# Slot-to-token table layout, its loading and on-chip derivation, and retimed routing and first-expert steps in the MoE token-shift kernel

A Trainium2 kernel in raw Bass, reviewed for correctness before it was run.

## The reference

~~~python
import numpy as np
import jax
import jax.numpy as jnp
def _softmax(x, axis=-1):
    return jax.nn.softmax(x, axis=axis)
def _gelu(x):
    return jax.nn.gelu(x, approximate=True)
def _silu(x):
    return jax.nn.silu(x)
def _sigmoid(x):
    return jax.nn.sigmoid(x)
def _layernorm(x, axis=-1, eps=1e-05):
    m = jnp.mean(x, axis=axis, keepdims=True)
    v = jnp.var(x, axis=axis, keepdims=True)
    return (x - m) / jnp.sqrt(v + eps)
def _scatter_add(tgt, idx, src, axis=0):
    return tgt.at[idx].add(src)
def _segment_sum(src, seg, n):
    return jax.ops.segment_sum(src, seg, n)
kernel_name = 'mk_cond_resid_d1_seqx_r2_3a38c0'
def setup_inputs(seed: int=0):
    np.random.seed(seed)
    _w = jnp.asarray
    def _rec_inputs():
        import jax
        import jax.numpy as jnp
        _rk = jax.random.key(seed)
        x = -0.0003929 + 0.9999 * jax.random.normal(jax.random.fold_in(_rk, 1), (8, 1024, 512), jnp.float32)
        _lenS = 1024 - jax.random.randint(jax.random.fold_in(_rk, 7), (8,), 0, max(1, 1024 // 4) + 1, jnp.int32)
        _lenS2 = 1024 - jax.random.randint(jax.random.fold_in(_rk, 8), (8,), 0, max(1, 1024 // 4) + 1, jnp.int32)
        itok_BxS_2_50255 = jax.random.randint(jax.random.fold_in(_rk, 11), (8, 1024), 2, 25128, jnp.int32)
        cond_1024 = -0.00920427 + 1.00102 * jax.random.normal(jax.random.fold_in(_rk, 12), (8, 512), jnp.float32)
        return (x, itok_BxS_2_50255, cond_1024)
    x, itok_BxS_2_50255, cond_1024 = _rec_inputs()
    def _L0_cond_setup():
        import jax, jax.numpy as jnp
        import numpy as np
        HASH_PRIME = 5099
        MIN_CAPACITY = 4
        key = jax.random.key(seed)
        ks = jax.random.split(key, 8)
        B, T, D, F, E = (8, 1024, 512, 1024, 16)
        return {'x': jax.random.normal(ks[0], (B, T, D), dtype=jnp.float32), 'token_ids': jax.random.randint(ks[1], (B, T), 0, 50257, dtype=jnp.int32), 'shift_state': jax.random.normal(ks[2], (B, D), dtype=jnp.float32), 'time_maa_k': jax.random.uniform(ks[3], (D,), dtype=jnp.float32), 'time_maa_r': jax.random.uniform(ks[4], (D,), dtype=jnp.float32), 'w_recept': jax.random.normal(ks[5], (D, D), dtype=jnp.float32) * 0.02, 'w_key': jax.random.normal(ks[6], (E, D, F), dtype=jnp.float32) * 0.02, 'w_value': jax.random.normal(ks[7], (E, F, D), dtype=jnp.float32) * 0.02}
    _L0_cond_all = _L0_cond_setup()
    _L0_cond_in = {k: v for k, v in _L0_cond_all.items() if k in ('time_maa_k', 'time_maa_r', 'w_recept', 'w_key', 'w_value')}
    del _L0_cond_all
    return {'x': x, 'itok_BxS_2_50255': itok_BxS_2_50255, 'cond_1024': cond_1024, 'L0_cond_time_maa_k': _L0_cond_in['time_maa_k'], 'L0_cond_time_maa_r': _L0_cond_in['time_maa_r'], 'L0_cond_w_recept': _L0_cond_in['w_recept'], 'L0_cond_w_key': _L0_cond_in['w_key'], 'L0_cond_w_value': _L0_cond_in['w_value']}
def reference(x, itok_BxS_2_50255, cond_1024, L0_cond_time_maa_k, L0_cond_time_maa_r, L0_cond_w_recept, L0_cond_w_key, L0_cond_w_value):
    import jax
    import jax.numpy as jnp
    def _L0_cond_ref(x, token_ids, shift_state, time_maa_k, time_maa_r, w_recept, w_key, w_value):
        import jax, jax.numpy as jnp
        import numpy as np
        HASH_PRIME = 5099
        MIN_CAPACITY = 4
        B, T, D = x.shape
        E = w_key.shape[0]
        N = B * T
        C = max(MIN_CAPACITY, N // E)
        xprev = jnp.concatenate([shift_state[:, None, :], x[:, :-1]], axis=1)
        dxprev = xprev - x
        xk = x + dxprev * time_maa_k
        xr = x + dxprev * time_maa_r
        e_idx = token_ids.reshape(N).astype(jnp.int32) * HASH_PRIME % E
        onehot = (e_idx[:, None] == jnp.arange(E, dtype=jnp.int32)[None, :]).astype(jnp.int32)
        pos = jnp.take_along_axis(jnp.cumsum(onehot, axis=0), e_idx[:, None], axis=1)[:, 0] - 1
        keep = pos < C
        slot = jnp.where(keep, e_idx * C + pos, E * C)
        xk_flat = xk.reshape(N, D)
        buf = jnp.zeros((E * C + 1, D), dtype=x.dtype).at[slot].set(xk_flat)
        expert_in = buf[:E * C].reshape(E, C, D)
        h = jnp.square(jax.nn.relu(jnp.einsum('ecd,edf->ecf', expert_in, w_key)))
        expert_out = jnp.einsum('ecf,efd->ecd', h, w_value)
        out_pad = jnp.concatenate([expert_out.reshape(E * C, D), jnp.zeros((1, D), dtype=x.dtype)], axis=0)
        y = out_pad[slot].reshape(B, T, D)
        r = jax.nn.sigmoid(jnp.einsum('btd,ed->bte', xr, w_recept))
        return r * y
    x = x + _L0_cond_ref(x, itok_BxS_2_50255, cond_1024, L0_cond_time_maa_k, L0_cond_time_maa_r, L0_cond_w_recept, L0_cond_w_key, L0_cond_w_value)
    return x
_drawn_inputs = setup_inputs
def setup_inputs(seed=0):
    import zlib
    import numpy as np
    out = dict(_drawn_inputs(seed))
    spreads = {}
    factors = {'cond_1024': 8.0, 'L0_cond_time_maa_r': 8.0, 'L0_cond_w_recept': 6.101}
    for name, (base, spread) in spreads.items():
        noise = np.random.default_rng([zlib.crc32(name.encode()), seed]).standard_normal(out[name].shape)
        drawn = base * np.exp(spread * noise) if base else spread * noise
        out[name] = jnp.asarray(drawn.astype(out[name].dtype))
    for name, factor in factors.items():
        out[name] = (out[name] * factor).astype(out[name].dtype)
    return out
~~~

## The kernel before

This version passed the check below.

Parts that the change does not touch are left out, as marked.

~~~python
import math
from contextlib import ExitStack
import concourse.bass as bass
from concourse import mybir
F32 = mybir.dt.float32
F32R = mybir.dt.float32r
BF16 = mybir.dt.bfloat16
I32 = mybir.dt.int32
ALU = mybir.AluOpType
ACT = mybir.ActivationFunctionType
AX_X = mybir.AxisListType.X
HASH_PRIME = 5099
P = 128
RAW_SLOTS = 3
H_SLOTS = 3
X_SLOTS = 3
BLOCK = 32
MIX_SLOTS = 5
WARM = 9
R_BANKS = 7
HALF = 256
def moe_token_shift(nc, x, pairs, xs_t, ids, maa_k, maa_r, w_recept_t, w_key, w_value, out, gates):
    B, T = ids.shape
    E, D, F = w_key.shape
    N = B * T
    C = N // E
    J = N // P
    ST = C // P
    A = N // P
    G = N // C
    Q = P // BLOCK
    DQ = D // Q
    SB = C // BLOCK
    GB = T // C
    KD, KF = D // P, F // P
    assert E & (E - 1) == 0 and E * C == N and T & (T - 1) == 0 and T % J == 0 and T % C == 0
    assert D == 512 and F == 2 * D and ST == KD == Q == 4 and KF == 8 and G == 16
    assert DQ == KD * BLOCK
    unhash = pow(HASH_PRIME, -1, E)
    CHUNK = F
    FPC = CHUNK // D
    NCH = KD + KF // FPC
    N_CONST = 6
    PE_COUNT, PE_DROP = 7, 13
    DVE_ROUTE = (1, 3, 4, 5, 7, 8, 9, 10, 12, 13, 15, 16, 19, 52)
    FIRST_XK = (56, 57, 58, 59, 60, 61, 62, 63)
    FIRST_KEY = (46, 49, 52, 55)
    FIRST_TILE = (0, 1, 1, 1, 1, 2, 3)
    LATE_TILES = 6
    with ExitStack() as ctx:
        def sb(name, shape, dt):
            return ctx.enter_context(nc.sbuf_tensor(name, shape, dt))
        def psum(name):
            return ctx.enter_context(nc.psum_tensor(name, [P, 512], F32))
        def sem(name):
            return ctx.enter_context(nc.semaphore(name))
        maar = sb("maar", [P, KD], F32)
        keep_r = sb("keep_r", [P, KD], F32)
        warm = sb("warm", [P, 512], BF16)
        maak = sb("maak", [P, KD], F32)
        sigmoid_table = sb("sigmoid_table", [P, 1], F32)
        tok_id = sb("tok_id", [P, J], I32)
        place = sb("place", [P, J], I32)
        tok_q = sb("tok_q", [P, Q * A], I32)
        lane_i = sb("lane_i", [P, 1], I32)
        quarter_i = sb("quarter_i", [P, 1], I32)
        quarter = sb("quarter", [P, 1], F32)
        mask = sb("mask", [P, A], F32)
        row_tok = sb("row_tok", [P, A], I32)
        row_pair = sb("row_pair", [P, E * SB], I32)
        raw = sb("raw", [P, RAW_SLOTS, CHUNK], F32)
        gate = sb("gate", [P, ST, D], F32)
        phase1_words = []
        with ExitStack() as phase1:
            def p1(name, shape, dt=F32):
                phase1_words.append(math.prod(shape[1:]))
                return phase1.enter_context(nc.sbuf_tensor(name, shape, dt))
            xT = p1("xT", [P, X_SLOTS, KD, 1 + C])
            wr_raw = p1("wr_raw", [P, KD, D])
            wr_hi = p1("wr_hi", [P, KD, D], F32R)
            wr_lo = p1("wr_lo", [P, KD, D], F32R)
            mix = p1("mix", [P, MIX_SLOTS, C])
            xr_hi = p1("xr_hi", [P, 2, KD, C], F32R)
            xr_lo = p1("xr_lo", [P, 2, KD, C], F32R)
        pair_odd = sb("pair_odd", [P, SB, 2 * DQ], F32)
        wv_hi = sb("wv_hi", [P, KF, D], F32R)
        wv_lo = sb("wv_lo", [P, KF, D], F32R)
        hid = sb("hid", [P, H_SLOTS, C], F32)
        h_hi = sb("h_hi", [P, KF, C], F32R)
        h_lo = sb("h_lo", [P, KF, C], F32R)
        sb("phase1_rest", [P, sum(phase1_words) - 4 * KF * C - H_SLOTS * C - SB * 2 * DQ], F32)
        with ExitStack() as routing:
            def rt(name, shape, dt=F32):
                return routing.enter_context(nc.sbuf_tensor(name, shape, dt))
            residue = rt("residue", [P, E], I32)
# ... lines 96 to 104 left out
            wide = {name: rt(name, [P, J], dt) for name, dt in (
                ("id_i", I32), ("id_low", I32), ("id_low_b", BF16), ("e_i", I32), ("e_f", F32),
                ("slot_keep", F32), ("within", F32), ("keep", F32), ("drop", F32), ("drop_cum", F32),
                ("drop_rank", F32), ("slot_drop", F32), ("slot_i", I32),
                ("b_i", I32), ("a_i", I32), ("ones_j", F32))}
            slot_base = rt("slot_base", [P, E])
            off = rt("off", [P, E])
# ... lines 112 to 132 left out
        slot_tok = nc.dram_tensor("slot_tok", (N, 1), I32, kind="Internal").ap()
# ... lines 134 to 140 left out
        s_mix_half = sem("s_mix_half")
        s_maak = sem("s_maak")
        s_wrec = [sem(f"s_wrec{k}") for k in range(KD)]
        s_raw = [sem(f"s_raw{i}") for i in range(RAW_SLOTS)]
# ... lines 145 to 158 left out
        s_place = sem("s_place")
        s_row_tok = sem("s_row_tok")
        s_put = [sem(f"s_put{i}") for i in range(4)]
        s_tok = sem("s_tok")
        s_rows = sem("s_rows")
        s_wrhi = sem("s_wrhi")
        s_wrlo = sem("s_wrlo")
# ... lines 166 to 202 left out
        def _(sp):
# ... lines 204 to 238 left out
            for k in range(KD):
                load_group(1, k)
            sp.dma_start(maak[:, :], maa_k[:, :]).then_inc(s_maak, 16)
            for n in range(RAW_SLOTS):
                load_weight(n)
# ... lines 244 to 258 left out
        def _(pool):
# ... lines 260 to 262 left out
            pool.wait_ge(s_maar, 16)
            pool.tensor_scalar(keep_r[:, :], maar[:, :], -1.0, 1.0, ALU.mult, ALU.add).then_inc(s_keep, 1)
            pool.memset(segment[:, :, :], 1.0).then_inc(s_zero, 1)
            pool.wait_ge(s_zero, 1)
            pool.memset(segment[:, :, 0:1], 0.0).then_inc(s_table, 1)
            pool.memset(tri[:, :], 1.0).then_inc(s_zero, 1)
            pool.memset(ones[:, :], 1.0).then_inc(s_const, 1)
            pool.wait_ge(s_zero, 2)
            pool.affine_select(out=tri[:, :], in_=tri[:, :], compare_op=ALU.is_gt, fill=0.0,
                               base=0, pattern=[[1, P]], channel_multiplier=-1).then_inc(s_const, 1)
            pool.iota(slot_base[:, :], [[C, E]], base=-1, channel_multiplier=0,
                      **small_ints).then_inc(s_const, 1)
            pool.memset(wide["ones_j"][:, :], 1.0).then_inc(s_const, 1)
            pool.iota(lane_i[:, :], [[0, 1]], base=0, channel_multiplier=1).then_inc(s_const, 1)
            pool.iota(slot_pos[:, :], [[P, ST]], base=0, channel_multiplier=1,
                      **small_ints).then_inc(s_const, 1)
            pool.iota(tok_id[:, :], [[1, J]], base=0, channel_multiplier=J).then_inc(s_zero, 1)
            def gather(table, e, t, rows, dst, s):
                a = e * ST + t
                pool.indirect_dma_start(dst, None, table,
                                        bass.IndirectOffsetOnAxis(rows[:, a:a + 1], 0)).then_inc(s, 16)
            def gather_cur(e, t):
                if e > 0:
                    pool.wait_ge(s_scat[t], 16 * e)
                gather(x, e, t, row_tok, xrow[:, t, :], s_cur[t])
            def gather_gate(e, t):
                if e > 0:
                    pool.wait_ge(s_res, (e - 1) * ST + t + 1)
                gather(gates, e, t, row_tok, gate[:, t, :], s_gat[t])
            def gather_pairs(e):
                if e == 2:
                    pool.wait_ge(s_first_block, 4 * KD)
                elif e > 2:
                    pool.wait_ge(s_block, 2 * KD * (e - 2))
                for i in range(SB):
                    a = e * SB + i
                    pool.indirect_dma_start(pair[e % 2][:, i, :], None, pairs,
                                            bass.IndirectOffsetOnAxis(row_pair[:, a:a + 1], 0)).then_inc(
                                                s_pair[e % 2] if e > 0 else s_pair_first[2 * i // SB], 16)
            def scatter(e, t):
                a = e * ST + t
                pool.wait_ge(s_res, e * ST + t + 1)
                pool.indirect_dma_start(out, bass.IndirectOffsetOnAxis(row_tok[:, a:a + 1], 0),
                                        xrow[:, t, :], None).then_inc(s_scat[t], 16)
            pool.wait_ge(s_zero, 3)
            pool.wait_ge(s_place, 1)
            for j in range(J):
                pool.indirect_dma_start(slot_tok, bass.IndirectOffsetOnAxis(place[:, j:j + 1], 0),
                                        tok_id[:, j:j + 1], None).then_inc(s_put[j % 4], 16)
            for i in range(4):
                pool.wait_ge(s_put[i], 16 * J // 4)
            for q in range(Q):
                lanes = slice(q * BLOCK, (q + 1) * BLOCK)
                pool.dma_start(tok_q[lanes, :].rearrange("r (b a) -> r b a", b=Q),
                               slot_tok.rearrange("(b r a) o -> r b (a o)", b=Q, r=BLOCK)).then_inc(s_tok, 16)
            pool.dma_start(row_tok[:, :], slot_tok.rearrange("(p a) o -> p (a o)", p=P)).then_inc(s_row_tok, 16)
            pool.wait_ge(s_rows, 1)
            gather_pairs(0)
            pool.wait_ge(s_row_tok, 16)
            for t in range(ST):
                gather_cur(0, t)
            await_mixed(pool, G * KD - 1)
            gather_pairs(1)
            for t in range(ST):
                pool.wait_ge(s_store[t], 16 * G)
            for t in range(ST):
                gather_gate(0, t)
            for e in range(E):
                if e + 2 < E:
                    gather_pairs(e + 2)
                for t in range(ST):
                    scatter(e, t)
                    if e + 1 < E:
                        gather_gate(e + 1, t)
                        if t > 0:
                            gather_cur(e + 1, t - 1)
                if e + 1 < E:
                    gather_cur(e + 1, ST - 1)
                if e + 2 == E:
                    pool.drain()
        def weight_dst(n, key, value):
            c = n % NCH
            return key[:, c, :] if c < KD else value[:, (c - KD) * FPC:(c - KD + 1) * FPC, :].rearrange(
                "p i d -> p (i d)")
        @block.scalar
        def _(act):
            def base_xr(n):
                g, k = divmod(n, KD)
                act.wait_ge(s_x[g % X_SLOTS][k], 16 * (g // X_SLOTS + 1))
                if g == 0:
                    act.wait_ge(s_keep, 1)
                if n >= MIX_SLOTS:
                    act.wait_ge(s_rlo, n - MIX_SLOTS + 1)
                act.activation(mix[:, n % MIX_SLOTS, :], xT[:, g % X_SLOTS, k, 1:1 + C], ACT.Copy,
                               scale=keep_r[:, k:k + 1]).then_inc(s_base, 1)
            def split_xr(g, k):
                n = g * KD + k
                await_mixed(act, n)
                if g >= 2:
                    if k < KD - 1:
                        act.wait_ge(s_chunk, (KD - 1) * (g - 2) + k + 1)
                    else:
                        act.wait_ge(s_R, ST * (g - 1))
                act.copy(xr_hi[:, g % 2, k, :], mix[:, n % MIX_SLOTS, :]).then_inc(s_rhi, 1)
            def sigmoids(g, tiles):
                for t in tiles:
# ... lines 369 to 372 left out
            def split_weight(n):
                e, c = divmod(n, NCH)
                act.wait_ge(s_raw[n % RAW_SLOTS], 16 * (n // RAW_SLOTS + 1))
                if n == 0:
                    act.wait_ge(s_place, 1)
                if e > 0 and c == 0:
                    act.wait_ge(s_U, KF * e)
                if e > 0 and c == KD:
                    act.wait_ge(s_D, ST * e)
                act.copy(weight_dst(n, wk_hi, wv_hi), raw[:, n % RAW_SLOTS, :]).then_inc(s_whi, 1)
            def split_first_xk(i):
                half, k = divmod(i, KD)
                cols = slice(half * HALF, (half + 1) * HALF)
                act.wait_ge(s_first_xk, i + 1)
                act.copy(xk_hi[:, k, cols], prev_t[:, k % 2, cols]).then_inc(s_first_xhi, 1)
            def split_xk(e, k):
                act.wait_ge(s_xk, (e - 1) * KD + k + 1)
                act.wait_ge(s_U, KF * e)
                act.copy(xk_hi[:, k, :], prev_t[:, k % 2, :]).then_inc(s_xhi, 1)
            def relu(n):
                act.wait_ge(s_U, n + 1)
                if n >= H_SLOTS:
                    act.wait_ge(s_hlo, n - H_SLOTS + 1)
                act.activation(hid[:, n % H_SLOTS, :], acc[n % 4][:, :], ACT.Relu).then_inc(s_relu, 1)
            def split_hidden(n):
                act.wait_ge(s_sq, n + 1)
                act.copy(h_hi[:, n % KF, :], hid[:, n % H_SLOTS, :]).then_inc(s_hhi, 1)
            def split_w_recept(k):
                act.wait_ge(s_wrec[k], 16)
                act.copy(wr_hi[:, k, :], wr_raw[:, k, :]).then_inc(s_wrhi, 1)
            act.dma_start(maar[:, :], maa_r[:, :]).then_inc(s_maar, 16)
            act.dma_start(wr_raw[:, 0, 0:HALF], w_recept_t[0:P, 0:HALF]).then_inc(s_wr_half, 16)
            act.wait_ge(s_warm, 1)
            act.activation(sigmoid_table[:, :], warm[:, 0:1], ACT.Sigmoid)
            act.wait_ge(s_wr_half, 16)
            act.copy(wr_hi[:, 0, 0:HALF], wr_raw[:, 0, 0:HALF])
            act.wait_ge(s_wrec[0], 16)
            act.copy(wr_hi[:, 0, HALF:D], wr_raw[:, 0, HALF:D]).then_inc(s_wrhi, 1)
            halves = (slice(0, HALF), slice(HALF, C))
            for i, h in enumerate(halves):
                act.wait_ge(s_mix_half, i + 1)
                act.copy(xr_hi[:, 0, 0, h], mix[:, 0, h]).then_inc(s_rhi, 1)
            act.wait_ge(s_x[0][1], 16)
            act.wait_ge(s_keep, 1)
            for h in halves:
                act.activation(mix[:, 1, h], xT[:, 0, 1, 1 + h.start:1 + h.stop], ACT.Copy,
                               scale=keep_r[:, 1:2]).then_inc(s_base_half, 1)
            split_w_recept(1)
            for i, h in enumerate(halves):
                act.wait_ge(s_mix_half, 3 + i)
                act.copy(xr_hi[:, 0, 1, h], mix[:, 1, h]).then_inc(s_rhi, 1)
            base_xr(2)
            for k in range(2, KD):
                split_w_recept(k)
                split_xr(0, k)
                base_xr(k + 1)
            for g in range(G):
                for k in range(KD):
                    if g + 1 < G:
                        if (g + 1) * KD + k + 1 < G * KD:
                            base_xr((g + 1) * KD + k + 1)
                        split_xr(g + 1, k)
                    if g * KD + k in FIRST_KEY:
                        split_weight(FIRST_KEY.index(g * KD + k))
                    if g * KD + k in FIRST_XK:
                        split_first_xk(FIRST_XK.index(g * KD + k))
                    if k == FIRST_TILE[min(g, len(FIRST_TILE) - 1)]:
                        sigmoids(g, (0,))
                    if g < LATE_TILES and k == FIRST_TILE[g] + 1:
                        sigmoids(g, (1, 2, 3))
                    elif g > LATE_TILES and k == 0:
                        sigmoids(g - 1, (1, 2, 3))
            sigmoids(G - 1, (1, 2, 3))
            for e in range(E):
                for m in range(KF):
                    n = e * KF + m
                    relu(n)
                    if m > 0:
                        split_hidden(n - 1)
                    if m < NCH - KD:
                        split_weight(e * NCH + KD + m)
                split_hidden(n)
                if e + 1 < E:
                    w = (e + 1) * NCH
                    for k in range(KD):
                        split_weight(w + k)
                        split_xk(e + 1, k)
        @block.vector
        def _(dve):
            steps = [0]
            v = {name: t[:, :] for name, t in wide.items()}
            def step(ins, read_next=True):
                steps[0] += 1
                ins.then_inc(s_route, 1)
                if read_next:
                    dve.wait_ge(s_route, steps[0])
            def over_j(w):
                return w[:, :].unsqueeze(2).to_broadcast([P, w.shape[1], J])
            def over(w, n):
                return w.unsqueeze(1).to_broadcast([P, n, w.shape[1]])
            by_token = prod[:, :, :].rearrange("p e j -> p (e j)").rearrange("p (j e) -> p j e", e=E)
            def residues():
                dve.wait_ge(s_table, 1)
                step(dve.tensor_scalar(residue[:, :], residue[:, :], E - 1, None, ALU.bitwise_and))
                step(dve.tensor_copy(residue_b[:, :], residue[:, :]), False)
            def routing():
                dve.wait_ge(s_ids, 16)
                step(dve.tensor_scalar(v["id_low"], v["id_i"], E - 1, None, ALU.bitwise_and))
                step(dve.tensor_copy(v["id_low_b"], v["id_low"]))
                step(dve.tensor_tensor(onehot[:, :, :], over(v["id_low_b"], E), over_j(residue_b),
                                       ALU.is_equal))
                yield
                dve.wait_ge(s_table, 2)
                dve.wait_ge(s_const, N_CONST)
                step(dve.tensor_tensor_scan(cum[:, :, :].rearrange("p e j -> p (e j)"),
                                            segment[:, :, :].rearrange("p e j -> p (e j)"),
                                            onehot[:, :, :].rearrange("p e j -> p (e j)"), 0.0,
                                            ALU.mult, ALU.add))
                dve.tensor_copy(totals[:, :], cum[:, :, J - 1]).then_inc(s_totals, 1)
                yield
                step(dve.tensor_scalar(v["e_i"], v["id_low"], HASH_PRIME % E, None, ALU.mult))
                step(dve.tensor_scalar(v["e_i"], v["e_i"], E - 1, None, ALU.bitwise_and))
                step(dve.tensor_copy(v["e_f"], v["e_i"]), False)
                yield
                dve.wait_ge(s_count, 1)
                step(dve.tensor_tensor(off[:, :], count_ps[:, 0:E], slot_base[:, :], ALU.add), False)
                step(dve.tensor_scalar(filled[:, :], count_ps[:, E:2 * E], float(C), None, ALU.min))
                step(dve.tensor_tensor(cum[:, :, :], cum[:, :, :], over_j(off), ALU.add), False)
                step(dve.tensor_scalar(empty[:, :], filled[:, :], -1.0, float(C), ALU.mult, ALU.add))
                yield
                step(dve.tensor_tensor(by_token.rearrange("p j e -> p e j"), cum[:, :, :], onehot[:, :, :],
                                       ALU.mult), False)
                step(dve.tensor_tensor_scan(empty_incl[:, :], v["ones_j"][:, 0:E], empty[:, :], 0.0,
                                            ALU.mult, ALU.add))
                yield
                step(dve.tensor_reduce(v["slot_keep"], by_token, AX_X, ALU.add), False)
                step(dve.tensor_tensor(empty_excl[:, :], empty_incl[:, :], empty[:, :], ALU.subtract))
                yield
                step(dve.scalar_tensor_tensor(v["within"], v["e_f"], -float(C), v["slot_keep"],
                                              ALU.mult, ALU.add))
                step(dve.tensor_scalar(v["drop"], v["within"], float(C), None, ALU.is_ge))
                step(dve.tensor_tensor_scan(v["drop_cum"], v["ones_j"], v["drop"], 0.0, ALU.mult,
                                            ALU.add))
                dve.tensor_copy(drop_total[:, :], v["drop_cum"][:, J - 1:J]).then_inc(s_drops, 1)
                yield
                step(dve.tensor_scalar(v["keep"], v["within"], float(C), None, ALU.is_lt))
                step(dve.tensor_tensor(v["slot_keep"], v["slot_keep"], v["keep"], ALU.mult), False)
                yield
                dve.wait_ge(s_count, 2)
                step(dve.tensor_scalar(v["drop_rank"], v["drop_cum"], drop_ps[:, 0:1], -1.0,
                                       ALU.add, ALU.add))
                step(dve.tensor_tensor(by_token, v["drop_rank"].unsqueeze(2).to_broadcast([P, J, E]),
                                       over(empty_excl[:, :], J), ALU.is_ge))
                yield
                step(dve.tensor_tensor(by_token, by_token, over(filled[:, :], J), ALU.mult))
                yield
                step(dve.tensor_reduce(v["slot_drop"], by_token, AX_X, ALU.add))
                yield
                step(dve.tensor_tensor(v["slot_drop"], v["slot_drop"], v["drop_rank"], ALU.add))
                step(dve.tensor_tensor(v["slot_drop"], v["slot_drop"], v["drop"], ALU.mult))
                step(dve.tensor_tensor(v["slot_i"], v["slot_keep"], v["slot_drop"], ALU.add))
                step(dve.tensor_scalar(v["a_i"], v["slot_i"], P.bit_length() - 1, None,
                                       ALU.logical_shift_right), False)
                step(dve.tensor_scalar(v["b_i"], v["slot_i"], P - 1, None, ALU.bitwise_and))
                dve.scalar_tensor_tensor(place[:, :], v["b_i"], A, v["a_i"], ALU.mult,
                                         ALU.add).then_inc(s_place, 1)
                yield
                step(dve.tensor_tensor(mask[:, :].rearrange("p (e t) -> p e t", t=ST),
                                       slot_pos[:, :].unsqueeze(1).to_broadcast([P, E, ST]),
                                       filled[:, :].unsqueeze(2).to_broadcast([P, E, ST]), ALU.is_lt))
                step(dve.tensor_scalar(quarter_i[:, :], lane_i[:, :], BLOCK.bit_length() - 1, None,
                                       ALU.logical_shift_right))
                step(dve.tensor_copy(quarter[:, :], quarter_i[:, :]))
                yield
                dve.wait_ge(s_tok, 16 * Q)
                dve.tensor_scalar(row_pair[:, :].rearrange("p (a b) -> p b a", b=Q),
                                  tok_q[:, :].rearrange("p (b a) -> p b a", b=Q), float(Q),
                                  quarter[:, 0:1], ALU.mult, ALU.add).then_inc(s_rows, 1)
                yield
            def mix_xr(g, k):
                n = g * KD + k
                slot = mix[:, n % MIX_SLOTS, :]
                dve.wait_ge(s_base, n - 1)
                dve.scalar_tensor_tensor(slot, xT[:, g % X_SLOTS, k, 0:C], maar[:, k:k + 1], slot,
                                         ALU.mult, ALU.add).then_inc(s_mix, 1)
            def split_xr(n):
                g, k = divmod(n, KD)
                await_high(dve, n)
                dve.tensor_tensor(xr_lo[:, g % 2, k, :], mix[:, n % MIX_SLOTS, :],
                                  xr_hi[:, g % 2, k, :].bitcast(F32), ALU.subtract).then_inc(s_rlo, 1)
            def split_weight(n):
                dve.wait_ge(s_whi, n + 1)
                dve.tensor_tensor(weight_dst(n, wk_lo, wv_lo), raw[:, n % RAW_SLOTS, :],
                                  weight_dst(n, wk_hi, wv_hi).bitcast(F32), ALU.subtract).then_inc(s_wlo, 1)
            def mix_first_xk(i):
                half, c = divmod(i, KD)
                blocks, cols = slice(half * SB // 2, (half + 1) * SB // 2), slice(half * HALF, (half + 1) * HALF)
                prev, cur = prev_t[:, c % 2, cols], cur_t[:, c % 2, cols]
                if c == 0:
                    dve.wait_ge(s_pair_first[half], 16 * SB // 2)
                if c >= 2:
                    dve.wait_ge(s_first_xlo, i - 1)
                for part, dst in enumerate((prev, cur)):
                    first = part * DQ + c * BLOCK
                    dve.transpose(dst.rearrange("p (s r) -> p s r", r=BLOCK),
                                  pair[0][:, blocks, first:first + BLOCK]).then_inc(s_first_block, 1)
                dve.wait_ge(s_first_block, 2 * i + 2)
                dve.tensor_tensor(prev, prev, cur, ALU.subtract).then_inc(s_first_diff, 1)
                dve.wait_ge(s_first_diff, i + 1)
                dve.scalar_tensor_tensor(prev, prev, maak[:, c:c + 1], cur,
                                         ALU.mult, ALU.add).then_inc(s_first_xk, 1)
            def split_first_xk(i):
                half, k = divmod(i, KD)
                cols = slice(half * HALF, (half + 1) * HALF)
                dve.wait_ge(s_first_xhi, i + 1)
                dve.tensor_tensor(xk_lo[:, k, cols], prev_t[:, k % 2, cols], xk_hi[:, k, cols].bitcast(F32),
                                  ALU.subtract).then_inc(s_first_xlo, 1)
            def mix_xk(e, c):
                n = (e - 1) * KD + c
                prev, cur = prev_t[:, c % 2, :], cur_t[:, c % 2, :]
                if c == 0:
                    dve.wait_ge(s_pair[e % 2], 16 * SB * (e // 2 + e % 2))
                if n >= 2:
                    dve.wait_ge(s_xlo, n - 1)
                elif n == 0:
                    dve.wait_ge(s_first_xlo, 2 * KD)
                for half, dst in enumerate((prev, cur)):
                    first = half * DQ + c * BLOCK
                    dve.transpose(dst.rearrange("p (s r) -> p s r", r=BLOCK),
                                  pair[e % 2][:, :, first:first + BLOCK]).then_inc(s_block, 1)
                dve.wait_ge(s_block, 2 * n + 2)
                dve.tensor_tensor(prev, prev, cur, ALU.subtract).then_inc(s_xdiff, 1)
                dve.wait_ge(s_xdiff, n + 1)
                dve.scalar_tensor_tensor(prev, prev, maak[:, c:c + 1], cur,
                                         ALU.mult, ALU.add).then_inc(s_xk, 1)
            def split_xk(e, k):
                dve.wait_ge(s_xhi, (e - 1) * KD + k + 1)
                dve.tensor_tensor(xk_lo[:, k, :], prev_t[:, k % 2, :], xk_hi[:, k, :].bitcast(F32),
                                  ALU.subtract).then_inc(s_xlo, 1)
            def square(n):
                dve.wait_ge(s_relu, n + 1)
                h = hid[:, n % H_SLOTS, :]
                dve.tensor_tensor(h, h, h, ALU.mult).then_inc(s_sq, 1)
            def split_hidden(n):
                dve.wait_ge(s_hhi, n + 1)
                dve.tensor_tensor(h_lo[:, n % KF, :], hid[:, n % H_SLOTS, :],
                                  h_hi[:, n % KF, :].bitcast(F32), ALU.subtract).then_inc(s_hlo, 1)
            def result(e, t):
# ... lines 621 to 624 left out
                dve.scalar_tensor_tensor(gate[:, t, :], acc[t][:, :], mask[:, n:n + 1], gate[:, t, :],
                                         ALU.mult, ALU.mult).then_inc(s_y, 1)
                dve.wait_ge(s_y, n + 1)
                dve.tensor_tensor(xrow[:, t, :], gate[:, t, :], xrow[:, t, :], ALU.add).then_inc(s_res, 1)
            def first_xr():
                halves = (slice(0, HALF), slice(HALF, C))
                here = [xT[:, 0, 0, 1 + h.start:1 + h.stop] for h in halves]
                for i, h in enumerate(halves):
                    dve.wait_ge((s_x_half, s_x[0][0])[i], 16)
                    dve.tensor_tensor(mix[:, 0, h], xT[:, 0, 0, h], here[i], ALU.subtract).then_inc(s_diff, 1)
                dve.wait_ge(s_maar, 16)
                for i, h in enumerate(halves):
                    dve.wait_ge(s_diff, i + 1)
                    dve.scalar_tensor_tensor(mix[:, 0, h], mix[:, 0, h], maar[:, 0:1], here[i],
                                             ALU.mult, ALU.add).then_inc(s_mix_half, 1)
                dve.wait_ge(s_wrhi, 1)
                dve.tensor_tensor(wr_lo[:, 0, :], wr_raw[:, 0, :], wr_hi[:, 0, :].bitcast(F32),
                                  ALU.subtract).then_inc(s_wrlo, 1)
                dve.wait_ge(s_mix_half, 2)
                await_high(dve, 0)
                dve.tensor_tensor(xr_lo[:, 0, 0, :], mix[:, 0, :], xr_hi[:, 0, 0, :].bitcast(F32),
                                  ALU.subtract).then_inc(s_rlo, 1)
            def second_xr():
                for i, h in enumerate((slice(0, HALF), slice(HALF, C))):
                    dve.wait_ge(s_base_half, i + 1)
                    dve.scalar_tensor_tensor(mix[:, 1, h], xT[:, 0, 1, h], maar[:, 1:2], mix[:, 1, h],
                                             ALU.mult, ALU.add).then_inc(s_mix_half, 1)
            route = routing()
            residues()
            first_xr()
            second_xr()
            mixed = 2
            for r in range(1 - KD, G * KD):
                n = r + KD
                while mixed < min(G * KD, n + (1 if n < KD else 2)):
                    mix_xr(*divmod(mixed, KD))
                    mixed += 1
                if r < 0:
                    dve.wait_ge(s_wrhi, n + 1)
                    dve.tensor_tensor(wr_lo[:, n, :], wr_raw[:, n, :], wr_hi[:, n, :].bitcast(F32),
                                      ALU.subtract).then_inc(s_wrlo, 1)
                if n < G * KD:
                    split_xr(n)
                if r in FIRST_KEY:
                    split_weight(FIRST_KEY.index(r))
                if r in DVE_ROUTE:
                    next(route)
                if r in FIRST_XK:
                    i = FIRST_XK.index(r)
                    if i == 0:
                        dve.wait_ge(s_maak, 16)
                    if i == KD:
                        split_first_xk(i - 1)
                    mix_first_xk(i)
                    if i > 0 and i != KD:
                        split_first_xk(i - 1)
            split_first_xk(2 * KD - 1)
            for e in range(E):
                for m in range(KF):
                    n = e * KF + m
                    square(n)
                    if m > 0:
                        split_hidden(n - 1)
                    if m < NCH - KD:
                        split_weight(e * NCH + KD + m)
                    elif m in (4, 6) and e + 1 < E:
                        mix_xk(e + 1, (m - 4) // 2)
                split_hidden(n)
                if e + 1 == E:
                    for t in range(ST):
                        result(e, t)
                    continue
                w = (e + 1) * NCH
                split_weight(w)
                split_xk(e + 1, 0)
                mix_xk(e + 1, 2)
                result(e, 0)
                split_weight(w + 1)
                split_xk(e + 1, 1)
                mix_xk(e + 1, 3)
                result(e, 1)
                split_weight(w + 2)
                split_xk(e + 1, 2)
                result(e, 2)
                split_weight(w + 3)
                split_xk(e + 1, 3)
                result(e, 3)
        @block.tensor
        def _(pe):
            def triple(bank, hi, lo, m_hi, m_lo, first, last):
                pe.matmul(bank[:, :], hi, m_hi, start=first, stop=False)
                pe.matmul(bank[:, :], hi, m_lo, start=False, stop=False)
                return pe.matmul(bank[:, :], lo, m_hi, start=False, stop=last)
            def warm_up():
                pe.wait_ge(s_warm, 1)
                for i in range(WARM):
                    pe.matmul(acc[0][:, :], warm[:, 0:P], warm[:, :], start=True, stop=True)
            def first_receptance(k):
                pe.wait_ge(s_wrhi, k + 1)
                for t in range(ST):
                    if t % 2 == 0:
                        await_high(pe, k, 1 + t // 2)
                    pe.matmul(r_bank(t)[:, :], xr_hi[:, 0, k, t * P:(t + 1) * P], wr_hi[:, k, :],
# ... lines 728 to 737 left out
            def receptance(g, k):
# ... lines 739 to 741 left out
                for t in range(ST):
                    n = g * ST + t
                    if k == 0 and n >= R_BANKS:
                        pe.wait_ge(s_sig, n - R_BANKS + 1)
                    rows = slice(t * P, (t + 1) * P)
                    mm = triple(r_bank(n), xr_hi[:, g % 2, k, rows], xr_lo[:, g % 2, k, rows],
                                wr_hi[:, k, :], wr_lo[:, k, :], k == 0, k == KD - 1)
# ... lines 749 to 761 left out
            def up(e, m):
# ... lines 763 to 767 left out
                else:
                    pe.wait_ge(s_y, (e - 1) * ST + m + 1)
                cols = slice(m * P, (m + 1) * P)
                for k in range(KD):
                    if m == 0:
# ... lines 773 to 780 left out
            def down(e, t):
                pe.wait_ge(s_relu, e * KF + 5 + t)
                rows = slice(t * P, (t + 1) * P)
                for k in range(KF):
                    if t == 0:
# ... lines 786 to 792 left out
            for g in range(G):
                for k in range(KD):
                    if g == 0 and k < KD - 1:
                        first_receptance(k)
                    else:
                        receptance(g, k)
                    for part, at in ((count, PE_COUNT), (count_drops, PE_DROP)):
                        if g * KD + k == at:
                            part()
            for e in range(E):
# ... lines 803 to 806 left out
def kernel(**inputs):
# ... lines 808 to 814 left out
    B, T, D = x.shape
    E, _, F = w_key.shape
    xs = _np.concatenate([cond[:, None, :], x], axis=1)
    q, c, r = P // BLOCK, D // P, BLOCK
    arrays = {
        "x": _np.ascontiguousarray(x).reshape(B * T, D),
# ... lines 821 to 834 left out
    args = [nc.dram_tensor(name, a.shape, _mybir.dt.from_np(a.dtype), kind="ExternalInput").ap()
            for name, a in arrays.items()]
    out = nc.dram_tensor("out", (B * T, D), _mybir.dt.float32, kind="ExternalOutput").ap()
    gates = nc.dram_tensor("gates", (B * T, D), _mybir.dt.float32, kind="Internal").ap()
# ... lines 839 to 842 left out
~~~

## The change

The slot-to-token table in DRAM is stored in blocks of 32 slots instead of 128, so that a partition's 256 entries are contiguous and already in the order `row_pair` needs. One broadcast DMA then fills `tok_q` in all four quadrants, replacing four smaller DMAs. `row_tok` is no longer loaded from DRAM; four VectorE copies pick it out of `tok_q`. The routing steps, the drop count on TensorE, one sigmoid position and the first expert's token mixing are moved to new places in the receptance loop to suit the shorter path.

~~~diff
--- before.py
+++ after.py
@@ -40,13 +40,13 @@
     CHUNK = F
     FPC = CHUNK // D
     NCH = KD + KF // FPC
     N_CONST = 6
-    PE_COUNT, PE_DROP = 7, 13
-    DVE_ROUTE = (1, 3, 4, 5, 7, 8, 9, 10, 12, 13, 15, 16, 19, 52)
-    FIRST_XK = (56, 57, 58, 59, 60, 61, 62, 63)
+    PE_COUNT, PE_DROP = 7, 12
+    DVE_ROUTE = (1, 3, 4, 5, 6, 7, 8, 9, 11, 12, 13, 14, 17, 51)
+    FIRST_XK = (57, 58, 59, 60, 61, 62, 63, 63)
     FIRST_KEY = (46, 49, 52, 55)
-    FIRST_TILE = (0, 1, 1, 1, 1, 2, 3)
+    FIRST_TILE = (0, 1, 1, 1, 2, 2, 3)
     LATE_TILES = 6
     with ExitStack() as ctx:
         def sb(name, shape, dt):
             return ctx.enter_context(nc.sbuf_tensor(name, shape, dt))
@@ -310,16 +310,13 @@
                 pool.indirect_dma_start(slot_tok, bass.IndirectOffsetOnAxis(place[:, j:j + 1], 0),
                                         tok_id[:, j:j + 1], None).then_inc(s_put[j % 4], 16)
             for i in range(4):
                 pool.wait_ge(s_put[i], 16 * J // 4)
-            for q in range(Q):
-                lanes = slice(q * BLOCK, (q + 1) * BLOCK)
-                pool.dma_start(tok_q[lanes, :].rearrange("r (b a) -> r b a", b=Q),
-                               slot_tok.rearrange("(b r a) o -> r b (a o)", b=Q, r=BLOCK)).then_inc(s_tok, 16)
-            pool.dma_start(row_tok[:, :], slot_tok.rearrange("(p a) o -> p (a o)", p=P)).then_inc(s_row_tok, 16)
+            pool.dma_start(tok_q[:, :], slot_tok.rearrange("(r a) o -> r (a o)", r=BLOCK).unsqueeze(0)
+                           .to_broadcast([Q, BLOCK, Q * A])).then_inc(s_tok, 16)
             pool.wait_ge(s_rows, 1)
             gather_pairs(0)
-            pool.wait_ge(s_row_tok, 16)
+            pool.wait_ge(s_row_tok, Q)
             for t in range(ST):
                 gather_cur(0, t)
             await_mixed(pool, G * KD - 1)
             gather_pairs(1)
@@ -433,10 +430,11 @@
                             base_xr((g + 1) * KD + k + 1)
                         split_xr(g + 1, k)
                     if g * KD + k in FIRST_KEY:
                         split_weight(FIRST_KEY.index(g * KD + k))
-                    if g * KD + k in FIRST_XK:
-                        split_first_xk(FIRST_XK.index(g * KD + k))
+                    for i, at in enumerate(FIRST_XK):
+                        if at == g * KD + k:
+                            split_first_xk(i)
                     if k == FIRST_TILE[min(g, len(FIRST_TILE) - 1)]:
                         sigmoids(g, (0,))
                     if g < LATE_TILES and k == FIRST_TILE[g] + 1:
                         sigmoids(g, (1, 2, 3))
@@ -530,12 +528,12 @@
                 yield
                 step(dve.tensor_tensor(v["slot_drop"], v["slot_drop"], v["drop_rank"], ALU.add))
                 step(dve.tensor_tensor(v["slot_drop"], v["slot_drop"], v["drop"], ALU.mult))
                 step(dve.tensor_tensor(v["slot_i"], v["slot_keep"], v["slot_drop"], ALU.add))
-                step(dve.tensor_scalar(v["a_i"], v["slot_i"], P.bit_length() - 1, None,
+                step(dve.tensor_scalar(v["a_i"], v["slot_i"], BLOCK.bit_length() - 1, None,
                                        ALU.logical_shift_right), False)
-                step(dve.tensor_scalar(v["b_i"], v["slot_i"], P - 1, None, ALU.bitwise_and))
-                dve.scalar_tensor_tensor(place[:, :], v["b_i"], A, v["a_i"], ALU.mult,
+                step(dve.tensor_scalar(v["b_i"], v["slot_i"], BLOCK - 1, None, ALU.bitwise_and))
+                dve.scalar_tensor_tensor(place[:, :], v["b_i"], Q * A, v["a_i"], ALU.mult,
                                          ALU.add).then_inc(s_place, 1)
                 yield
                 step(dve.tensor_tensor(mask[:, :].rearrange("p (e t) -> p e t", t=ST),
                                        slot_pos[:, :].unsqueeze(1).to_broadcast([P, E, ST]),
@@ -543,12 +541,15 @@
                 step(dve.tensor_scalar(quarter_i[:, :], lane_i[:, :], BLOCK.bit_length() - 1, None,
                                        ALU.logical_shift_right))
                 step(dve.tensor_copy(quarter[:, :], quarter_i[:, :]))
                 yield
-                dve.wait_ge(s_tok, 16 * Q)
-                dve.tensor_scalar(row_pair[:, :].rearrange("p (a b) -> p b a", b=Q),
-                                  tok_q[:, :].rearrange("p (b a) -> p b a", b=Q), float(Q),
-                                  quarter[:, 0:1], ALU.mult, ALU.add).then_inc(s_rows, 1)
+                dve.wait_ge(s_tok, 16)
+                dve.tensor_scalar(row_pair[:, :], tok_q[:, :], float(Q), quarter[:, 0:1], ALU.mult,
+                                  ALU.add).then_inc(s_rows, 1)
+                for q in range(Q):
+                    lanes = slice(q * BLOCK, (q + 1) * BLOCK)
+                    dve.tensor_copy(row_tok[lanes, :], tok_q[lanes, :].rearrange(
+                        "p (a b) -> p b a", b=Q)[:, q, :]).then_inc(s_row_tok, 1)
                 yield
             def mix_xr(g, k):
                 n = g * KD + k
                 slot = mix[:, n % MIX_SLOTS, :]
@@ -668,17 +669,17 @@
                 if r in FIRST_KEY:
                     split_weight(FIRST_KEY.index(r))
                 if r in DVE_ROUTE:
                     next(route)
-                if r in FIRST_XK:
-                    i = FIRST_XK.index(r)
-                    if i == 0:
-                        dve.wait_ge(s_maak, 16)
-                    if i == KD:
-                        split_first_xk(i - 1)
-                    mix_first_xk(i)
-                    if i > 0 and i != KD:
-                        split_first_xk(i - 1)
+                for i, at in enumerate(FIRST_XK):
+                    if at == r:
+                        if i == 0:
+                            dve.wait_ge(s_maak, 16)
+                        if i == KD:
+                            split_first_xk(i - 1)
+                        mix_first_xk(i)
+                        if i > 0 and i != KD:
+                            split_first_xk(i - 1)
             split_first_xk(2 * KD - 1)
             for e in range(E):
                 for m in range(KF):
                     n = e * KF + m
~~~

## The check

The check is the build for the chip, then a run in the instruction-level simulator with its race detector on. The run must end, and the outputs must be finite and agree with the reference within bounds. The ways it can end:

A. it passes
B. a data race: two accesses to the same memory (SBUF, PSUM or DRAM) that nothing orders, a PSUM bank conflict among them
C. a semaphore race: a wait that different increments can meet, or an increment or clear that is not ordered with a wait and can change what the wait sees
D. deadlock or hang: instructions wait on each other for ever, whether the build finds the cycle, the simulator stops, or the run times out
E. NaN or inf turns up in an output or on the way
F. wrong values: finite, but they differ from the reference by more than the check allows
G. a read of memory that was never written or still holds another tile's data, or an access out of bounds
H. the build refuses the kernel: no space, an operand or instruction that the hardware rules do not allow, or a check of the builder such as low-precision accumulation
I. the chip stops the program with an error

## The review, before the run

**Index layout.** Now `a_i = slot >> 5`, `b_i = slot & 31` and `place = b*256 + a`, at most 31*256+255 = 8191, still a permutation of N = 8192.
- `slot_tok[r*256+a]` therefore holds the token of slot 32a+r. The broadcast puts it in `tok_q[32q+r, a]` for every q.
- `row_pair[32q+r, a] = 4*token + q`, the same table as before, where column 4a'+b meant slot 128a'+32b+r. The maximum is 32767, exact in fp32.
- `row_tok[32q+r, a']` takes `tok_q[.., 4a'+q]`, which is slot 128a'+32q+r. That is the old `row_tok`, and it agrees with `slot_pos` and `mask`.

**The new DMA** deserves the least trust. The destination is [128, 256]; the source is [4, 32, 256] with a leading step of 0.
- Both have 32768 elements, and flat order maps (q, r) to partition 32q+r.
- The destination keeps partitions in dim 0, and only the source repeats, which is legal.
- The Trainium skill's page "DMA: Bandwidth & Descriptors" describes a leading zero-stride broadcast as a cost in engines, not an error. It also says a SWDGE DMA posts all 16 increments whatever its shape, so `wait_ge(s_tok, 16)` means landed.
- What remains open is whether the builder insists on equal shapes, or splits the partition dimension badly when matching them.

**Ordering of the tables.**
- The `slot_tok` writes are closed by the four `s_put` waits (16 DMAs, 256 each) before the read.
- `row_pair` is guarded by `s_rows`.
- `row_tok` has four copies at +1 each on one in-order engine, and Pool's `wait_ge(s_row_tok, Q)` needs all four. Every gather or scatter using `row_tok` follows that wait.
- `tok_q`, `row_tok`, `row_pair` and `quarter` are allocated outside the reused routing region. The copies that run after `s_rows` therefore cannot meet gathers into reused space.
- The copies start at partitions 0, 32, 64 and 96, with input and output in the same quadrant and one tensor input.

**Routing generator.** There are 14 yields and 14 entries in `DVE_ROUTE`.
- Step 4 (r=5) waits for the count at PE position 7. Low splits are done through 9, so this is safe.
- Step 7 gives `s_drops` at r=8. Step 9 (r=11) waits for the drop count, now at PE position 12.
- Position 12 needs low split 12; VectorE has done 15. It also needs `s_sig` up to 9, that is group 2 tile 0, which ScalarE does at position 9 once PE finishes position 11.
- VectorE's mix of 16 at r=11 needs `base_xr(16)` at ScalarE position 11, behind group 2's sigmoids. Those need PE position 11, not 12. No cycle.
- `place` at r=14 and the row tables at r=51 come before the first pair wait at r=57. `split_weight(0)` still waits for `s_place`, and step 13 (r=17) is long past by position 46.

**`FIRST_TILE[4]` = 2.** Group 4's sigmoids fall at positions 18 and 19. PE position 19 needs low split 19 (r=15). PE position 20 needs `s_sig` 17, given at ScalarE position 18. Group 5 already used this relative pattern. The hidden store and load order on sync is taken to be uniform over groups.

**`FIRST_XK` with 63 twice.** The old `.index()` would have lost an item; both engines now enumerate.
- VectorE at r=63 runs mix 6, split 5, mix 7, split 6; split 7 follows the loop.
- Mix 6 needs `s_first_xlo` ≥ 5 (split 4, at r=62). Mix 7 needs 6 (split 5, just issued).
- Split 6 needs ScalarE's seventh high copy, which needs only mix 6. The eighth high copy needs mix 7, already issued.
- Counts stay at 8 for `s_first_xk`, `s_first_xhi` and `s_first_xlo`, and 16 for `s_first_block`, matching `4 * KD`.
- Slots of `prev_t` and `cur_t` are rewritten only after the low split that last read that slot of `prev_t`.

**PSUM.** The drop matmul waits for `s_drops`, after VectorE read the counts. Seven receptance banks appear to leave the count bank separate, as before.

**Numerics.** The receptance and expert arithmetic is unchanged.

Chances: A 0.84, B 0.02, C 0.01, D 0.02, E 0.005, F 0.025, G 0.015, H 0.06, I 0.005.
Forecast: A.

## The result

The version passed the check. It also gave the right result on a Trainium2 chip.

## An earlier try

An earlier version of this change deadlocked:

~~~text
DeadlockException: Deadlock detected!
simulate(): machine quiescent with 31 timeline(s) still parked — deadlock:
  core 0 I-2935: parked on SemWait { wait: SyncWait { sync_type: semaphore, id: 185, ant_name: Some("s_U"), wait_mode: sem_ge_imm, wait_value: Some(1), wait_reg: None }, receive_overhead_ns: 8 }
  core 0 I-2937: parked on DeviceAcquire { device: Engine { engine: Activation, component: WAIT_STAGE }, role: OTHER, parts: DeviceParts { mask: 65535, mode: 0 } }
  core 0 I-2939: parked on DeviceAcquire { device: Engine { engine: Activation, component: WAIT_STAGE }, role: OTHER, parts: DeviceParts { mask: 65535, mode: 0 } }
  core 0 I-2941: parked on DeviceAcquire { device: Engine { engine: Activation, component: WAIT_STAGE }, role: OTHER, parts: DeviceParts { mask: 65535, mode: 0 } }
  core 0 I-2943: parked on DeviceAcquire { device: Engine { engine: Activation, component: WAIT_STAGE }, role: OTHER, parts: DeviceParts { mask: 65535, mode: 0 } }
  core 0 I-2945: parked on DeviceAcquire { device: Engine { engine: Activation, component: WAIT_STAGE }, role: OTHER, parts: DeviceParts { mask: 65535, mode: 0 } }
[cut]
~~~

From that version to this one:

~~~diff
--- before.py
+++ after.py
@@ -37,19 +37,19 @@
     assert D == 512 and F == 2 * D and ST == KD == Q == 4 and KF == 8 and G == 16
     assert DQ == KD * BLOCK
     unhash = pow(HASH_PRIME, -1, E)
     CHUNK = F
     FPC = CHUNK // D
     NCH = KD + KF // FPC
     N_CONST = 6
     PE_COUNT, PE_DROP = 7, 12
     DVE_ROUTE = (1, 3, 4, 5, 6, 7, 8, 9, 11, 12, 13, 14, 17, 51)
-    FIRST_XK = (57, 58, 59, 60, 61, 62, 63)
+    FIRST_XK = (57, 58, 59, 60, 61, 62, 63, 63)
     FIRST_KEY = (46, 49, 52, 55)
     FIRST_TILE = (0, 1, 1, 1, 2, 2, 3)
     LATE_TILES = 6
     with ExitStack() as ctx:
         def sb(name, shape, dt):
             return ctx.enter_context(nc.sbuf_tensor(name, shape, dt))
         def psum(name):
             return ctx.enter_context(nc.psum_tensor(name, [P, 512], F32))
         def sem(name):
@@ -425,20 +425,21 @@
                 base_xr(k + 1)
             for g in range(G):
                 for k in range(KD):
                     if g + 1 < G:
                         if (g + 1) * KD + k + 1 < G * KD:
                             base_xr((g + 1) * KD + k + 1)
                         split_xr(g + 1, k)
                     if g * KD + k in FIRST_KEY:
                         split_weight(FIRST_KEY.index(g * KD + k))
-                    if g * KD + k in FIRST_XK:
-                        split_first_xk(FIRST_XK.index(g * KD + k))
+                    for i, at in enumerate(FIRST_XK):
+                        if at == g * KD + k:
+                            split_first_xk(i)
                     if k == FIRST_TILE[min(g, len(FIRST_TILE) - 1)]:
                         sigmoids(g, (0,))
                     if g < LATE_TILES and k == FIRST_TILE[g] + 1:
                         sigmoids(g, (1, 2, 3))
                     elif g > LATE_TILES and k == 0:
                         sigmoids(g - 1, (1, 2, 3))
             sigmoids(G - 1, (1, 2, 3))
             for e in range(E):
                 for m in range(KF):
@@ -663,27 +664,27 @@
                     dve.wait_ge(s_wrhi, n + 1)
                     dve.tensor_tensor(wr_lo[:, n, :], wr_raw[:, n, :], wr_hi[:, n, :].bitcast(F32),
                                       ALU.subtract).then_inc(s_wrlo, 1)
                 if n < G * KD:
                     split_xr(n)
                 if r in FIRST_KEY:
                     split_weight(FIRST_KEY.index(r))
                 if r in DVE_ROUTE:
                     next(route)
-                if r in FIRST_XK:
-                    i = FIRST_XK.index(r)
-                    if i == 0:
-                        dve.wait_ge(s_maak, 16)
-                    if i == KD:
-                        split_first_xk(i - 1)
-                    mix_first_xk(i)
-                    if i > 0 and i != KD:
-                        split_first_xk(i - 1)
+                for i, at in enumerate(FIRST_XK):
+                    if at == r:
+                        if i == 0:
+                            dve.wait_ge(s_maak, 16)
+                        if i == KD:
+                            split_first_xk(i - 1)
+                        mix_first_xk(i)
+                        if i > 0 and i != KD:
+                            split_first_xk(i - 1)
             split_first_xk(2 * KD - 1)
             for e in range(E):
                 for m in range(KF):
                     n = e * KF + m
                     square(n)
                     if m > 0:
                         split_hidden(n - 1)
                     if m < NCH - KD:
                         split_weight(e * NCH + KD + m)
~~~

## Which parts matter

Each of these was run through the same check:

- the change without its part at lines 314 to 321 (from `for q in range(Q):`) of the kernel before: failed with a semaphore race ("SemaphoreRace: DVE (I-4355) waits for semaphore $161 s_tok >= 16, which can be met by Pool (I-779) (incremented it to 16) and also by Pool (I-782) (incremented it to 64): on hardware the wait may pass after either.")
- the change without its part at lines 547 to 550 (from `dve.wait_ge(s_tok, 16 * Q)`) of the kernel before: deadlocked ("DeadlockException: Deadlock detected! / simulate(): machine quiescent with 17 timeline(s) still parked — deadlock: /   core 0 I-2847: parked on SemWait { wait: SyncWait { sync_type: semaphore, id: 167, ant_name: Some("s_mix"), wait_mode: sem_ge_imm, wait_value: Some(56), wait_reg: None }, receive_overhead_ns: 4 }")
- the change without its part at lines 672 to 680 (from `if r in FIRST_XK:`) of the kernel before: deadlocked ("DeadlockException: Deadlock detected! / simulate(): machine quiescent with 24 timeline(s) still parked — deadlock: /   core 0 I-2923: parked on SemWait { wait: SyncWait { sync_type: semaphore, id: 177, ant_name: Some("s_first_xk"), wait_mode: sem_ge_imm, wait_value: Some(8), wait_reg: None }, receive_overhead_ns: 8 }")

## Why

**Table layout.** `a_i` is now the slot shifted by `BLOCK.bit_length() - 1`, which is 5. `b_i` is the slot masked with 31, and `place` is `b_i` times `Q * A` (256) plus `a_i`. Row `r` of the table then holds slots `32a + r` for `a` from 0 to 255.

The broadcast copies that row to partition `32q + r` for each `q`. `row_pair` becomes `4*token + q`, and `row_tok` picks column `4a' + q`, which is slot `128a' + 32q + r`. A slip such as leaving the old shift of 7 with the new mask and factor would send four slots to the same entry and leave three quarters of the table unwritten. That was not run.

**`s_tok`.** One DMA adds 16 and `dve.wait_ge(s_tok, 16)` needs all of it. With the DMA part (lines 314 to 321) left out, the four old DMAs share the semaphore with that wait. The detector refused it: a wait for 16 "can be met by Pool (I-779)" and also by a DMA that "incremented it to 64".

With the VectorE part (lines 547 to 550) left out, the wait is for `16 * Q`, that is 64, and only 16 ever come. VectorE stops there at r = 51, the last entry of `DVE_ROUTE`. By then its loop has run `mix_xr` for items 2 to 56, which is 55 increments of `s_mix`. The report shows a wait on `s_mix` for 56, one more than VectorE had given. Pool's `pool.wait_ge(s_rows, 1)` is also unmet at that point.

**`row_tok`.** Four copies add 1 each, and `pool.wait_ge(s_row_tok, Q)` needs all four before any gather or scatter reads the tensor. A smaller count could let a gather start before all four quarters were written. That was not run alone.

**First-expert steps.** Eight items, `i` from 0 to 7, must run on both engines, because VectorE ends with `split_first_xk(2 * KD - 1)`, which waits for `s_first_xhi` to reach 8.

The earlier try had seven entries in `FIRST_XK`. In code order, ScalarE makes its seventh and last high copy at position 63, then reaches `relu(0)`. VectorE leaves its loop and waits for an eighth high copy that no instruction makes. ScalarE's wait for `s_U >= 1` fits `relu(0)`, the one ScalarE wait shown with that value. Only part of TensorE's `up` is printed.

The list now has 63 twice, and both engines enumerate it. With the VectorE part (lines 672 to 680) left out, `FIRST_XK.index(63)` gives 6, so item 7 is never mixed. ScalarE reaches `split_first_xk(7)` at position 63 and waits for `s_first_xk >= 8`. VectorE, past its loop, waits for the eighth `s_first_xhi`, which comes only after that ScalarE wait. The printed wait on `s_first_xk` for 8 matches.

In the passing version VectorE at r = 63 issues mix 6, split 5, mix 7, split 6. Mix 7 waits for six low splits, and split 5 is the sixth. Split 6 waits for the seventh high copy, whose own wait is for mix 6. So neither engine waits on something behind its own wait.

**Not settled.** No run isolates ScalarE's enumeration, the new `PE_DROP`, the new `FIRST_TILE` entry or the layout arithmetic. The pass covers them together, and the TensorE waits and sigmoid increments they rest on are partly in omitted lines.

## On a chip

This version also gave the right result on a Trainium2 chip, so correctness there is shown for the inputs that were run. Speed is not shown: the Trainium skill's page "DMA: Bandwidth & Descriptors" says that a leading zero-stride broadcast can confine a DMA to as many engines as it has copies, which would be four here, but also notes an exception for some direct SWDGE copies.

## The review in hindsight

The forecast was right. Three of its steps were borne out by runs.

It counted one +16 against `wait_ge(s_tok, 16)`. The two runs that each left out one side of that pair failed, one with a semaphore race and one with a deadlock.

It wrote that "The old `.index()` would have lost an item; both engines now enumerate", and the run without the VectorE part deadlocked on the eighth `s_first_xk`. It also checked that the counts of `s_first_xk`, `s_first_xhi` and `s_first_xlo` stay at 8 and ordered mix 6, split 5, mix 7 and split 6 by hand. The earlier try, with seven entries, shows that this was the count to make.

It gave the least trust to the broadcast DMA and left open whether the builder would accept the unequal shapes. The pass closes that. Two places rested on assumption, both marked as such: the order of the stores on the sync engine, and a count bank apart from the receptance banks. Both lie in omitted lines.

## What to carry to other kernels

When several DMAs are merged into one, the total that the DMAs add (still 16 each) and the value that the waiter asks for must change together: each half alone failed here, one as a semaphore race and one as a deadlock. When a schedule is a list of loop positions, check that the number of entries equals the number of steps the later waits count on. If a position may appear twice, check that every engine reads the list by enumeration, because `.index()` returns only the first match.
